# A change to a kernel

A Trainium2 kernel in raw Bass. Each change is traced through the code before it is run; then its result is given, and at the end why.

## The inputs

From the reference program:

~~~python
kernel_name = 'mk_recurrent_d1_jaxref_r8_e7a584'
_drawn_inputs = setup_inputs
def setup_inputs(seed: int=0):
    np.random.seed(seed)
    _w = jnp.asarray
    def _L0_attn_setup():
        import jax, jax.numpy as jnp
        import numpy as np
        DIM = 512
        N_HEADS = 32
        HEAD_DIM = DIM // N_HEADS
        key = jax.random.key(seed)
        k0, k1, k2, k3, k4 = jax.random.split(key, 5)
        B, T = (2, 256)
        x = jax.random.normal(k0, (B, T, DIM), dtype=jnp.float32)
        s = 1.0 / np.sqrt(DIM)
        wq = jax.random.normal(k1, (DIM, DIM), dtype=jnp.float32) * s
        wk = jax.random.normal(k2, (DIM, HEAD_DIM), dtype=jnp.float32) * s
        wv = jax.random.normal(k3, (DIM, HEAD_DIM), dtype=jnp.float32) * s
        wo = jax.random.normal(k4, (DIM, DIM), dtype=jnp.float32) * s
        return {'x': x, 'wq': wq, 'wk': wk, 'wv': wv, 'wo': wo}
    _L0_attn_in = _L0_attn_setup()
    def _L0_ffn_setup():
        import jax, jax.numpy as jnp
        import numpy as np
        THRESHOLD = 3.0
        def _ste_quant_rows(a):
            scale = jnp.max(jnp.abs(a), axis=-1, keepdims=True) / 127.0
            scale = jnp.maximum(scale, 1e-08)
            q = jnp.clip(jnp.round(a / scale), -127.0, 127.0) * scale
            return a + jax.lax.stop_gradient(q - a)
        def _linear8bit(x, W, b):
            col_max = jnp.max(jnp.abs(x), axis=tuple(range(x.ndim - 1)))
            outlier = col_max > THRESHOLD
            x_in = jnp.where(outlier, 0.0, x)
            x_out = jnp.where(outlier, x, 0.0)
            y = _ste_quant_rows(x_in) @ _ste_quant_rows(W).T
            y = y + x_out @ W.T + b
            return y
        key = jax.random.key(seed)
        k1, k2, k3, k4, k5 = jax.random.split(key, 5)
        dim1, dim2 = (512, 2048)
        x = jax.random.normal(k1, (4, 256, dim1), dtype=jnp.float32)
        W1 = jax.random.normal(k2, (dim2, dim1), dtype=jnp.float32) * 0.02
        b1 = jax.random.normal(k3, (dim2,), dtype=jnp.float32) * 0.01
        W2 = jax.random.normal(k4, (dim1, dim2), dtype=jnp.float32) * 0.02
        b2 = jax.random.normal(k5, (dim1,), dtype=jnp.float32) * 0.01
        return {'x': x, 'W1': W1, 'b1': b1, 'W2': W2, 'b2': b2}
    _L0_ffn_in = _L0_ffn_setup()
    _d = {'L0_attn_x': _L0_attn_in['x'], 'L0_attn_wq': _L0_attn_in['wq'], 'L0_attn_wk': _L0_attn_in['wk'], 'L0_attn_wv': _L0_attn_in['wv'], 'L0_attn_wo': _L0_attn_in['wo'], 'L0_ffn_W1': _L0_ffn_in['W1'], 'L0_ffn_b1': _L0_ffn_in['b1'], 'L0_ffn_W2': _L0_ffn_in['W2'], 'L0_ffn_b2': _L0_ffn_in['b2']}
    _x0 = _d['L0_attn_x']
    _d['L0_attn_x'] = jax.random.normal(jax.random.fold_in(jax.random.key(seed), 1), (4, 512, 512), dtype=_x0.dtype)
    del _x0
    return _d
def setup_inputs(seed=0):
    import zlib
    import numpy as np
    out = dict(_drawn_inputs(seed))
    spreads = {}
    factors = {'L0_ffn_b1': 64.0, 'L0_ffn_b2': 62.185}
    for name, (base, spread) in spreads.items():
        noise = np.random.default_rng([zlib.crc32(name.encode()), seed]).standard_normal(out[name].shape)
        drawn = base * np.exp(spread * noise) if base else spread * noise
        out[name] = jnp.asarray(drawn.astype(out[name].dtype))
    for name, factor in factors.items():
        out[name] = (out[name] * factor).astype(out[name].dtype)
    return out
~~~

## The kernel

This version passes the check below. Parts that the changes do not touch are left out, as marked.

~~~python
from contextlib import ExitStack
import concourse.bass as bass
from concourse import mybir
ALU = mybir.AluOpType
ACT = mybir.ActivationFunctionType
AX_X = mybir.AxisListType.X
F32 = mybir.dt.float32
F32R = mybir.dt.float32r
BF16 = mybir.dt.bfloat16
P = 128
BANK = 512
LN_EPS = 1e-5
# ... lines 13 to 17 left out
def block_layernorm_attention_ffn(nc, x, wq, wk, wv, wo, W1, b1, W2, b2, out):
    B, T, D = x.shape
# ... lines 20 to 22 left out
    N = B * T
    KT = D // P
    NT = N // P
    QT = T // P
    FT = F // P
# ... lines 28 to 30 left out
    assert T == BANK and D == BANK and HD == 16 and H * HD == D
# ... lines 32 to 36 left out
    SPILL = 7
    h_d = nc.dram_tensor("h_scratch", (SPILL, P, N), F32, kind="Internal").ap()
    w2t_d = nc.dram_tensor("w2t_scratch", (FT, P, D), F32, kind="Internal").ap()
    with ExitStack() as whole:
# ... lines 41 to 45 left out
        ps = whole.enter_context(nc.psum_tensor("ps", [P, 8, BANK], F32))
# ... lines 47 to 67 left out
        def fill_spare(i):
            spare = slice(6 * HD, P)
# ... lines 70 to 80 left out
        xth = [sp_(f"xth{i}", [P, KT, BANK], F32R) for i in range(2)]
        xtl = [sp_(f"xtl{i}", [P, KT, BANK], F32R) for i in range(2)]
# ... lines 83 to 120 left out
        def stack_queries(sp, u):
            b, f = divmod(u, KT)
            tok = slice(T * b, T * (b + 1))
            for hp in range(NPAIR):
                src = slice(2 * HD * hp, 2 * HD * (hp + 1))
# ... lines 126 to 140 left out
        def rows_of(g):
            return slice(QT * (g % 2), QT * (g % 2 + 1))
        with nc.Block() as block:
# ... lines 144 to 231 left out
            def _(act):
# ... lines 233 to 236 left out
                def high(use, dst):
                    n = a_at[use]
                    act.wait_ge(s_pa, n + 1)
                    nc.scalar.copy(dst, ps[:, n % 8, :]).then_inc(s_pah, 1)
                deviation(0)
                act.wait_ge(s_wload["wkv"], 16 * 7)
                nc.scalar.copy(wkvh[:, :, :], wkv_in[:, :, :]).then_inc(s_wh, 1)
                act.wait_ge(s_wload["wq"], 16)
                nc.scalar.copy(wqh[:, :, :], wq_in).then_inc(s_wh, 1)
                for kind, g, k in a_order:
# ... lines 247 to 252 left out
                    if kind == "kv":
# ... lines 254 to 257 left out
                        nc.scalar.copy(kvf, ps[:, n % 8, :])
                        nc.scalar.copy(kvh.bitcast(F32R), ps[:, n % 8, :]).then_inc(s_pah, 1)
                    if kind == "q":
                        high(("q", g, k), big_h[:, k, T * g:T * (g + 1)])
                    if kind == "b1":
                        act.wait_ge(s_wload["wo"], 16)
                        nc.scalar.copy(woh[:, :, :], wo_in).then_inc(s_wh, 1)
            @block.vector
            def _(dve):
# ... lines 267 to 271 left out
                def layernorm(g):
                    r = slice(QT * g, QT * (g + 1))
# ... lines 274 to 357 left out
            def _(pe):
# ... lines 359 to 372 left out
                for kind, g, k in a_order:
# ... lines 374 to 388 left out
                    if kind == "q":
                        if g == 0 and k == 0:
                            pe.wait_ge(s_wl, 2)
                        c = slice(P * k, P * (k + 1))
# ... lines 393 to 413 left out
        NP_ = NPAIR * sum(T - P * k for k in range(QT))
        probs = [sa(f"probs{p}", [P, NP_]) for p in range(2)]
        P_OFF = [NPAIR * sum(T - P * j for j in range(k)) for k in range(QT)]
# ... lines 417 to 499 left out
        def projected(g, after=0):
# ... lines 501 to 512 left out
        def tail_tile(g, after=0):
# ... lines 514 to 531 left out
        with nc.Block() as block:
            def evict(act, b, j):
# ... lines 534 to 538 left out
                nc.scalar.copy(projected_rows(i), ps[:, bank_of(("o", b, j)), :]).then_inc(s_ob, 1)
# ... lines 540 to 650 left out
            def _(act):
                for g in range(STEPS):
# ... lines 653 to 665 left out
                    if u >= 0:
                        act.wait_ge(s_d2, 3 * (u + 1))
                        nc.scalar.copy(attended(big_h, u),
# ... lines 669 to 673 left out
                    if maximized(g, MAX_AT + 1) >= 0:
# ... lines 675 to 679 left out
                        nc.scalar.copy(mhl[:, :], ps[0:2 * HPF, MISCB, :]).then_inc(s_mh, 1)
# ... lines 681 to 684 left out
                    if i >= 0:
                        act.wait_ge(s_tt, i + 1)
                        nc.scalar.copy(big_h[:, :, P * i:P * (i + 1)],
# ... lines 688 to 774 left out
            def _(pe):
                def max_piece(u, c):
# ... lines 777 to 785 left out
                    for qt, own, p0, npar in PIECES[m]:
                        rows = slice(0, P if own else 6 * HD)
                        keys = slice(P * qt, P * qt + P) if own else slice(0, P * qt)
# ... lines 789 to 831 left out
                def project(b, j, k):
# ... lines 833 to 838 left out
                    c = slice(P * j, P * (j + 1))
# ... lines 840 to 861 left out
                            pv(unit_at(g, at), p, group)
                    if maximized(g, MAX_AT) >= 0:
                        maxima(maximized(g, MAX_AT))
                    if projected(g)[0] >= 0:
                        project(*projected(g))
                    i = tail_tile(g)
                    if i >= 0:
                        pe.wait_ge(s_tr[i % 2], 16 * (i // 2 + 1))
                        if i < NMAX:
                            pe.wait_ge(s_red, CH * U)
                        else:
                            pe.wait_ge(s_xlo, i - NMAX + 1)
                        for k in range(KT):
                            last = nc.tensor.transpose(ps[:, MAXB[i % NMAX], P * k:P * (k + 1)],
                                                       tail_rows[:, i % 2, P * k:P * (k + 1)], ident[:, :])
                        last.then_inc(s_tt, 1)
        attn_ctx.close()
        ffn = ExitStack()
        sf = sb_in(ffn)
        ON = FT - SPILL
        h_on = sf("h_on", [P, ON, N])
        absmax = sf("absmax", [P, N])
        w2_scale = sf("w2_scale", [P, KT])
        magic2 = sf("magic2", [P, FT])
        am2 = sf("am2", [P, NT])
        h_scale = sf("h_scale", [P, NT])
        h_rec = sf("h_rec", [P, NT])
        w1n_0 = sf("w1n0", [P, D])
        w2n = sf("w2n", [P, F])
        habs = sf("habs", [P, N])
        one = ExitStack()
        s1 = sb_in(one)
        NC = N // BANK
        xe = [ob[:, i, :] for i in range(2)]
        w1n = [w1n_0, s1("w1n1", [P, D])]
        w1t = [w1t_0, s1("w1t_second", [P, D])]
        w1h = [s1(f"w1h{i}", [P, KT, P], F32R) for i in range(2)]
        w1l = [s1(f"w1l{i}", [P, KT, P], F32R) for i in range(2)]
# ... lines 900 to 905 stand in the diff
        s_w2n = sem("w2_loaded")
        s_w2st = sem("w2_scale_step")
        s_w2s = sem("w2_scaled")
        s_aux = sem("aux_full")
        s_w1hi = sem("w1_high")
        s_w1lo = sem("w1_low")
        s_w2ev = sem("w2_evicted")
        s_w2st_d = [sem(f"w2_stored{i}") for i in range(2)]
        s_hb = sem("h_full")
        s_he = sem("h_evicted")
        s_hst = [sem(f"h_stored{i}") for i in range(2)]
        s_cm = sem("feature_max_step")
        s_c2 = sem("feature_magic_ready")
        s_ab = sem("h_abs_ready")
        s_acc = sem("absmax_step")
        s_t2 = sem("absmax_transposed")
        def w2_chunk(f):
            return 1 if f else NC - 1
        def late_x(f, c):
            return range(EARLY + 2 * c - 2, EARLY + 2 * c) if f == 0 and c in (1, 2) else ()
        aux = [("w1", 0)]
        for f in range(FT):
            for c in range(NC):
                aux += [("x", i) for i in late_x(f, c)]
                if c == w2_chunk(f):
                    aux.append(("w2", f))
                if c == 2 and f + 1 < FT:
                    aux.append(("w1", f + 1))
        aux_at = {use: n for n, use in enumerate(aux)}
        one.close()
        two = ExitStack()
        s2 = sb_in(two)
        HALF = N // 2
        rec_row, w2_row = w2n, w1n_0
        b2_row = s2("b2_row", [P, D])
        hq = [habs[:, HALF * i:HALF * (i + 1)] for i in range(2)]
        hl_ = [s2(f"hload{i}", [P, HALF]) for i in range(2)]
        w2f = [ob[:, i, :] for i in range(2)]
# ... lines 944 to 947 left out
        RB = KT
        hqh = [big_h[:, i, 0:HALF] for i in range(RB)]
        hql = [big_l[:, i, 0:HALF] for i in range(RB)]
        w2h = [big_h[:, i, HALF:HALF + D] for i in range(RB)]
        w2l = [big_l[:, i, HALF:HALF + D] for i in range(RB)]
        HT = HALF // P
        ab4 = absmax[:, :].rearrange("p (i d) -> p i d", i=4)
        yb = [ab4[:, i, :] for i in range(4)] + [yb2[:, i, :] for i in range(4)]
        assert len(yb) == HT
        ORDER = list(range(SPILL, FT)) + list(range(SPILL))
        M2 = 2 * FT
        loads = [m for m in range(M2) if ORDER[m % FT] < SPILL]
        load_at = {m: n for n, m in enumerate(loads)}
        s_b2 = sem("b2_loaded")
        s_sc = sem("token_scale_step")
        s_bc = sem("broadcast_full")
        s_rr = sem("broadcast_evicted")
        s_rm2 = sem("first_rows_scaled")
        s_r1 = sem("first_rows_rounded")
        s_r2 = sem("first_rows_high")
        s_r3 = sem("first_rows_low")
        s_w2f = [sem(f"w2f_loaded{i}") for i in range(2)]
        s_hl = [sem(f"hload_loaded{i}") for i in range(2)]
        s_q1 = sem("h_scaled")
        s_q2 = sem("h_rounded")
        s_q3 = sem("h_high")
        s_q4 = sem("h_low")
        s_v2 = sem("w2_rounded")
        s_v3 = sem("w2_high2")
        s_v4 = sem("w2_low2")
        s_mm = sem("round_multiplied")
        s_sum = sem("sums_complete")
        s_y1 = sem("y_scaled")
        s_y2 = sem("y_biased")
        s_y3 = sem("y_biased_by_vector")
        s_g = sem("gate_ready")
        s_sol = [sem(f"attended_loaded{i}") for i in range(LB)]
        s_late = [sem(f"late_rows_loaded{i}") for i in range(HT)]
        s_gz = sem("gated")
        s_z = sem("residual_added")
# ... lines 988 to 994 stand in the diff
            return h_on[:, i - HT, 0:D], h_on[:, i - HT, D:2 * D]
        def round_multiplied(engine, m):
            hf, kk = divmod(m, FT)
            if kk == FT - 1:
                engine.wait_ge(s_sum, HT * (hf + 1))
            else:
                engine.wait_ge(s_mm, (FT - 1) * hf + kk + 1)
        with nc.Block() as block:
            def abs_h(act, f):
                act.wait_ge(s_c2, 2 * (f + 1))
                if f:
                    act.wait_ge(s_acc, f + 1)
                nc.scalar.activation(habs[:, :], h_tile(f), ACT.Abs, scale=inl2[:, f:f + 1]).then_inc(s_ab, 1)
            def h_tile(f):
                return hs[f % 2][:, :] if f < SPILL else h_on[:, f - SPILL, :]
            @block.sync
            def _(sp):
                def load_x(i):
                    if i < EARLY + 2:
                        sp.wait_ge(s_obs[(i - EARLY) % 2], 16 * (NT // 2 - 1))
                    else:
                        sp.wait_ge(s_aux, aux_at[("x", i - 2)] + 1)
                    sp.dma_start(xe[(i - EARLY) % 2], xe_d[P * i:P * (i + 1), :]).then_inc(s_xel[(i - EARLY) % 2], 16)
                def load_w1(f):
# ... lines 1019 to 1024 stand in the diff
                load_w1(2)
                sp.dma_start(w2n[:, :], W2[0:P, :]).then_inc(s_w2n, 16)
                for i in range(EARLY + 2, NT):
                    load_x(i)
# ... lines 1029 to 1034 stand in the diff
                                 w2e[f % 2][:, :].rearrange("p (q o) -> p q o", q=KT)).then_inc(s_w2st_d[f % 2], 16)
                    if part == KT - 1 and j + 1 < KT:
                        sp.dma_start(w2n[:, :], W2[P * (j + 1):P * (j + 2), :]).then_inc(s_w2n, 16)
                    if f < SPILL:
                        sp.wait_ge(s_he, NC * (f + 1))
                        sp.dma_start(h_d[f, :, :], hs[f % 2][:, :]).then_inc(s_hst[f % 2], 16)
# ... lines 1041 to 1050 stand in the diff
                    if n >= 2:
                        sp.wait_ge(s_q1, loads[n - 2])
                    sp.dma_start(hl_[n % 2][:, :], h_d[ORDER[kk], :, HALF * hf:HALF * (hf + 1)]
                                 ).then_inc(s_hl[n % 2], 16)
                def load_last(i):
                    if LB <= i < HT:
                        sp.wait_ge(s_z, i - LB + 1)
                    if i == HT:
                        sp.wait_ge(s_q1, FT + ON - 1)
                    loaded = s_sol[i % LB] if i < HT else s_late[i - HT]
                    so_to, x_to = partners(i)
                    sp.dma_start(so_to, so_d[P * i:P * (i + 1), :]).then_inc(loaded, 16)
                    sp.dma_start(x_to, x_rows[P * i:P * (i + 1), :]).then_inc(loaded, 16)
# ... lines 1064 to 1073 stand in the diff
                for i in range(2):
                    sp.wait_ge(s_obs[i], 16 * (NT // 2 - 1))
                for i in range(LB):
                    load_last(i)
                for m in range(M2):
                    if m in load_at and load_at[m] + 2 < len(loads):
                        load_h(load_at[m] + 2)
                    if m + 2 < M2:
                        load_w2(m + 2)
                    i = m - FT - 4
                    if 0 <= i < HT:
                        store(i)
                        if i + LB < HT:
                            load_last(i + LB)
                    if FT + ON <= m:
                        for i in range(HT + (m - FT - ON) * HT // SPILL, HT + (m - FT - ON + 1) * HT // SPILL):
                            load_last(i)
                for i in range(HT, NT):
                    store(i)
                for i in range(HT):
                    sp.wait_ge(s_out[i], 16 * NT // HT)
            @block.gpsimd
            def _(pool):
                nc.gpsimd.memset(absmax[:, :], 0.0).then_inc(s_acc, 1)
                def round_w1(f):
                    pool.wait_ge(s_w1m, f + 1)
                    nc.gpsimd.tensor_tensor(w1t[f % 2][:, :], w1t[f % 2][:, :], magic_row[:, :],
                                            ALU.subtract).then_inc(s_w1r, 1)
                for f in range(FT):
                    if f + 1 < FT:
                        round_w1(f + 1)
                pool.wait_ge(s_b2, 16)
                def bias(i):
                    pool.wait_ge(s_y1, i + 1)
                    nc.gpsimd.tensor_tensor(yb[i % HT], yb[i % HT], b2_row[:, :], ALU.add).then_inc(s_y2, 1)
                def residual(i):
                    pool.wait_ge(s_gz, i + 1)
                    nc.gpsimd.tensor_tensor(yb[i % HT], yb[i % HT], partners(i)[1],
                                            ALU.add).then_inc(s_z, 1)
                for i in range(NT):
                    if i not in BIAS_BY_DVE:
                        bias(i)
                    if i % HT:
                        residual(i - 1)
                    if i % HT == HT - 1:
# ... lines 1119 to 1124 stand in the diff
                    if f >= 2:
                        act.wait_ge(s_hb, NC * (f - 1))
                    nc.scalar.copy(w1h[f % 2][:, :, :].rearrange("p k f -> p (k f)"),
                                   ps[:, 4 + n % 4, :]).then_inc(s_w1hi, 1)
                def high_x(i):
                    n = aux_at[("x", i)]
                    act.wait_ge(s_aux, n + 1)
                    nc.scalar.copy(big_h[:, :, P * i:P * (i + 1)],
                                   ps[:, 4 + n % 4, :].rearrange("p (k t) -> p k t", k=KT)).then_inc(s_xh, 1)
                high_w1(0)
                for f in range(FT):
                    for c in range(NC):
                        for i in late_x(f, c):
                            high_x(i)
                        if c == w2_chunk(f):
                            n = aux_at[("w2", f)]
                            act.wait_ge(s_aux, n + 1)
                            if f >= 2:
                                act.wait_ge(s_w2st_d[f % 2], 16 * (f // 2))
                            nc.scalar.copy(w2e[f % 2][:, :], ps[:, 4 + n % 4, :]).then_inc(s_w2ev, 1)
                        act.wait_ge(s_hb, NC * f + c + 1)
                        if c == 0 and 2 <= f < SPILL:
                            act.wait_ge(s_hst[f % 2], 16 * (f // 2))
                            act.wait_ge(s_cm, f - 1)
                        nc.scalar.activation(h_tile(f)[:, BANK * c:BANK * (c + 1)], ps[:, c, :], ACT.Identity,
                                             bias=b1_col[:, f:f + 1], scale=w1_scale[:, f:f + 1]).then_inc(s_he, 1)
                        if c == (0 if f == FT - 1 else 1) and f:
                            abs_h(act, f - 1)
                        if c == 2 and f + 1 < FT:
                            high_w1(f + 1)
# ... lines 1155 to 1188 stand in the diff
                        silu(m - FT - 2)
                for i in range(HT, NT):
                    silu(i)
            @block.vector
            def _(dve):
                def scale_w1(f):
                    dve.wait_ge(s_w1n[f % 2], 16 * (f // 2 + 1))
                    nc.vector.tensor_reduce(cst[:, 0:1], w1n[f % 2][:, :], AX_X, ALU.max,
                                            apply_absolute_value=True).then_inc(s_w1st, 1)
                    dve.wait_ge(s_w1st, 3 * f + 1)
                    nc.vector.tensor_scalar(w1_scale[:, f:f + 1], cst[:, 0:1], 1.0 / QMAX, SCALE_MIN, ALU.mult,
                                            ALU.max).then_inc(s_w1st, 1)
                    dve.wait_ge(s_w1st, 3 * f + 2)
                    nc.vector.reciprocal(cst[:, 1:2], w1_scale[:, f:f + 1]).then_inc(s_w1st, 1)
                    dve.wait_ge(s_w1st, 3 * f + 3)
                    if f >= 2:
                        dve.wait_ge(s_aux, aux_at[("w1", f - 2)] + 1)
                    nc.vector.scalar_tensor_tensor(out=w1t[f % 2][:, :], in0=w1n[f % 2][:, :], scalar=cst[:, 1:2],
                                                   in1=magic_row[:, :], op0=ALU.mult, op1=ALU.add).then_inc(s_w1m, 1)
                def low_w1(f):
                    n = aux_at[("w1", f)]
                    dve.wait_ge(s_w1hi, f + 1)
                    nc.vector.tensor_tensor(w1l[f % 2][:, :, :].rearrange("p k f -> p (k f)"), ps[:, 4 + n % 4, :],
                                            w1h[f % 2][:, :, :].rearrange("p k f -> p (k f)").bitcast(F32),
                                            ALU.subtract).then_inc(s_w1lo, 1)
                def low_x(i):
                    n = aux_at[("x", i)]
                    dve.wait_ge(s_xh, i + 1)
                    nc.vector.tensor_tensor(big_l[:, :, P * i:P * (i + 1)],
                                            ps[:, 4 + n % 4, :].rearrange("p (k t) -> p k t", k=KT),
                                            big_h[:, :, P * i:P * (i + 1)].bitcast(F32),
                                            ALU.subtract).then_inc(s_xlo, 1)
                def scale_w2(j):
                    dve.wait_ge(s_w2n, 16 * (j + 1))
                    nc.vector.tensor_reduce(cst[:, 2:3], w2n[:, :], AX_X, ALU.max,
                                            apply_absolute_value=True).then_inc(s_w2st, 1)
                    dve.wait_ge(s_w2st, 3 * j + 1)
                    nc.vector.tensor_scalar(w2_scale[:, j:j + 1], cst[:, 2:3], 1.0 / QMAX, SCALE_MIN, ALU.mult,
# ... lines 1227 to 1231 left out
                def feature_max(f):
                    dve.wait_ge(s_he, NC * (f + 1))
                    nc.vector.tensor_reduce(inl2[:, f:f + 1], h_tile(f), AX_X, ALU.max,
                                            apply_absolute_value=True).then_inc(s_cm, 1)
                    dve.wait_ge(s_cm, f + 1)
                    nc.vector.tensor_scalar(magic2[:, f:f + 1], inl2[:, f:f + 1], THRESHOLD, MAGIC, ALU.is_le,
                                            ALU.mult).then_inc(s_c2, 1)
                    nc.vector.tensor_scalar(inl2[:, f:f + 1], inl2[:, f:f + 1], THRESHOLD, None,
                                            ALU.is_le).then_inc(s_c2, 1)
                def accumulate_max(f):
                    dve.wait_ge(s_ab, f + 1)
                    dve.wait_ge(s_acc, f + 1)
                    nc.vector.tensor_tensor(absmax[:, :], absmax[:, :], habs[:, :], ALU.max).then_inc(s_acc, 1)
                def token_scales(g):
                    r = slice(QT * g, QT * (g + 1))
                    dve.wait_ge(s_t2, g + 1)
                    nc.vector.tensor_reduce(am2[:, r], ps[:, 4 + g, :].rearrange("p (j f) -> p j f", j=QT), AX_X,
                                            ALU.max).then_inc(s_sc, 1)
                    dve.wait_ge(s_sc, 3 * g + 1)
                    nc.vector.tensor_scalar(h_scale[:, r], am2[:, r], 1.0 / QMAX, SCALE_MIN, ALU.mult,
                                            ALU.max).then_inc(s_sc, 1)
                    dve.wait_ge(s_sc, 3 * g + 2)
                    nc.vector.reciprocal(h_rec[:, r], h_scale[:, r]).then_inc(s_sc, 1)
                def quantize_w2(m):
                    f = ORDER[m % FT]
                    dve.wait_ge(s_w2f[m % 2], 16 * (m // 2 + 1))
                    if m >= 2:
                        dve.wait_ge(s_v4, m - 1)
                    nc.vector.tensor_scalar(w2f[m % 2], w2f[m % 2], magic2[:, f:f + 1],
                                            magic2[:, f:f + 1], ALU.add, ALU.subtract).then_inc(s_v2, 1)
                def quantize_h(m):
                    hf, kk = divmod(m, FT)
                    f = ORDER[kk]
                    t = slice(HALF * hf, HALF * (hf + 1))
# ... lines 1266 to 1271 left out
                    if m == FT:
                        dve.wait_ge(s_rr, NC + 1)
                    if m == 2:
                        dve.wait_ge(s_r3, NC // 2)
                    if m > 2:
                        dve.wait_ge(s_q4, m - 2)
                    nc.vector.tensor_tensor(hq[m % 2], src, rec_row[:, t], ALU.mult).then_inc(s_q1, 1)
                    dve.wait_ge(s_q1, m)
                    nc.vector.tensor_scalar(hq[m % 2], hq[m % 2], magic2[:, f:f + 1],
                                            magic2[:, f:f + 1], ALU.add, ALU.subtract).then_inc(s_q2, 1)
                def low_w2(m):
                    dve.wait_ge(s_v3, m + 1)
                    nc.vector.tensor_tensor(w2l[m % RB], w2f[m % 2], w2h[m % RB].bitcast(F32),
                                            ALU.subtract).then_inc(s_v4, 1)
                def low_h(m):
                    dve.wait_ge(s_q3, m)
                    nc.vector.tensor_tensor(hql[m % RB], hq[m % 2], hqh[m % RB].bitcast(F32),
                                            ALU.subtract).then_inc(s_q4, 1)
                def scale_rows(c):
                    dve.wait_ge(s_rr, c + 2)
                    r = slice(BANK * c, BANK * (c + 1))
                    nc.vector.tensor_tensor(hq[0][:, r], h_on[:, 0, r], rec_row[:, r], ALU.mult).then_inc(s_rm2, 1)
                def round_rows(c):
                    dve.wait_ge(s_rm2, c + 1)
                    r = slice(BANK * c, BANK * (c + 1))
                    nc.vector.tensor_scalar(hq[0][:, r], hq[0][:, r], magic2[:, SPILL:SPILL + 1],
                                            magic2[:, SPILL:SPILL + 1], ALU.add, ALU.subtract).then_inc(s_r1, 1)
                def low_rows(c):
                    dve.wait_ge(s_r2, c + 1)
                    r = slice(BANK * c, BANK * (c + 1))
                    nc.vector.tensor_tensor(hql[0][:, r], hq[0][:, r], hqh[0][:, r].bitcast(F32),
                                            ALU.subtract).then_inc(s_r3, 1)
                def take(i):
                    if i == 0:
                        dve.wait_ge(s_rr, NC + 1)
                    dve.wait_ge(s_sum, i + 1)
                    if i >= HT:
                        dve.wait_ge(s_out[i % HT], 16)
                    nc.vector.scalar_tensor_tensor(out=yb[i % HT], in0=ps[:, i % HT, :],
                                                   scalar=h_scale[:, i:i + 1], in1=w2_row[:, :],
                                                   op0=ALU.mult, op1=ALU.mult).then_inc(s_y1, 1)
                def add_bias(i):
                    dve.wait_ge(s_y1, i + 1)
                    nc.vector.tensor_tensor(yb[i % HT], yb[i % HT], b2_row[:, :], ALU.add).then_inc(s_y3, 1)
                def gate(i):
                    dve.wait_ge(s_g, i + 1)
                    if i < HT:
                        dve.wait_ge(s_sol[i % LB], 32 * (i // LB + 1))
                    else:
                        dve.wait_ge(s_late[i - HT], 32)
                    nc.vector.tensor_tensor(yb[i % HT], yb[i % HT], partners(i)[0],
                                            ALU.mult).then_inc(s_gz, 1)
                low_w1(0)
                scale_w1(1)
                scale_w2(0)
                for f in range(FT):
                    if f == 0:
                        for i in range(EARLY, NT):
                            low_x(i)
                    if f:
                        feature_max(f - 1)
                    if f + 2 < FT:
                        scale_w1(f + 2)
                    if f + 1 < FT:
                        low_w1(f + 1)
                    if f % KT == KT - 1 and f + 1 < FT:
                        scale_w2((f + 1) // KT)
                    if f:
                        accumulate_max(f - 1)
                f = FT - 1
# ... lines 1342 to 1349 stand in the diff
                                            ALU.max, apply_absolute_value=True).then_inc(s_cm, 1)
                dve.wait_ge(s_cm, f + NC)
                nc.vector.tensor_reduce(inl2[:, f:f + 1], cmax[:, :], AX_X, ALU.max).then_inc(s_cm, 1)
                dve.wait_ge(s_cm, f + NC + 1)
                nc.vector.tensor_scalar(magic2[:, f:f + 1], inl2[:, f:f + 1], THRESHOLD, MAGIC, ALU.is_le,
                                        ALU.mult).then_inc(s_c2, 1)
                nc.vector.tensor_scalar(inl2[:, f:f + 1], inl2[:, f:f + 1], THRESHOLD, None,
                                        ALU.is_le).then_inc(s_c2, 1)
# ... lines 1358 to 1384 stand in the diff
                            take(i)
                    if 0 <= m - FT - 3 < HT:
                        gate(m - FT - 3)
                dve.wait_ge(s_b2, 16)
                take(HT)
                for i in range(HT + 1, NT):
                    take(i)
                    if i in BIAS_BY_DVE:
                        add_bias(i)
                    if i > HT + 1:
                        gate(i - 2)
                gate(NT - 2)
                gate(NT - 1)
            @block.tensor
            def _(pe):
                def aux_bank(use):
                    n = aux_at[use]
                    if n >= 4:
                        kind, i = aux[n - 4]
                        pe.wait_ge({"x": s_xlo, "w1": s_w1lo, "w2": s_w2ev}[kind], i + 1)
                    return ps[:, 4 + n % 4, :]
                def transpose_x(i):
                    dst = aux_bank(("x", i))
                    pe.wait_ge(s_xel[(i - EARLY) % 2], 16 * ((i - EARLY) // 2 + 1))
                    for k in range(KT):
                        last = nc.tensor.transpose(dst[:, P * k:P * (k + 1)], xe[(i - EARLY) % 2][:, P * k:P * (k + 1)],
                                                   ident[:, :])
                    last.then_inc(s_aux, 1)
                def transpose_w1(f):
                    dst = aux_bank(("w1", f))
                    pe.wait_ge(s_w1r, f + 1)
                    for k in range(KT):
                        last = nc.tensor.transpose(dst[:, P * k:P * (k + 1)], w1t[f % 2][:, P * k:P * (k + 1)],
                                                   ident[:, :])
                    last.then_inc(s_aux, 1)
                def transpose_w2(f):
                    j, part = divmod(f, KT)
                    dst = aux_bank(("w2", f))
                    pe.wait_ge(s_w2s, j + 1)
                    for q in range(KT):
                        c = P * (KT * part + q)
                        last = nc.tensor.transpose(dst[:, P * q:P * (q + 1)], w2n[:, c:c + P], ident[:, :])
                    last.then_inc(s_aux, 1)
                def spread(src, bank):
                    for j in range(QT):
                        last = nc.tensor.matmul(ps[:, bank, P * j:P * (j + 1)], src[:, j:j + 1].broadcast_to([P, P]),
                                                ident[:, :], start=True, stop=True)
                    last.then_inc(s_bc, 1)
                transpose_w1(0)
                for f in range(FT):
                    pe.wait_ge(s_w1lo, f + 1)
                    for c in range(NC):
                        for i in late_x(f, c):
                            transpose_x(i)
                        if c == w2_chunk(f):
                            transpose_w2(f)
                        if c == 2 and f + 1 < FT:
                            transpose_w1(f + 1)
                        if f == 0:
                            pe.wait_ge(s_xlo, QT * (c + 1))
                        if f:
                            pe.wait_ge(s_he, NC * (f - 1) + c + 1)
                        t = slice(BANK * c, BANK * (c + 1))
                        dst = ps[:, c, :]
                        for k in range(KT):
                            nc.tensor.matmul(dst, w1h[f % 2][:, k, :], big_h[:, k, t], start=(k == 0), stop=False)
                            nc.tensor.matmul(dst, w1h[f % 2][:, k, :], big_l[:, k, t], start=False, stop=False)
                            last = nc.tensor.matmul(dst, w1l[f % 2][:, k, :], big_h[:, k, t], start=False,
                                                    stop=(k == KT - 1))
                        last.then_inc(s_hb, 1)
                pe.wait_ge(s_he, NC * FT)
# ... lines 1456 to 1467 stand in the diff
                    nc.tensor.matmul(ps[:, i, :], hqh[m % RB][:, t], w2h[m % RB], start=(kk == 0), stop=False)
                    nc.tensor.matmul(ps[:, i, :], hqh[m % RB][:, t], w2l[m % RB], start=False, stop=False)
                    return nc.tensor.matmul(ps[:, i, :], hql[m % RB][:, t], w2h[m % RB], start=False,
                                            stop=(kk == FT - 1))
                def ready(m):
                    pe.wait_ge(s_v4, m + 1)
                    pe.wait_ge(s_q4, m)
                def spread_scales(g):
                    pe.wait_ge(s_sc, 3 * g + 3)
# ... lines 1477 to 1489 stand in the diff
                    elif i >= QT:
                        pe.wait_ge(s_sc, 3 * (i - QT) + 1)
                    last = multiply(0, i)
                last.then_inc(s_mm, 1)
                for m in range(1, M2 - TOGETHER):
                    hf, kk = divmod(m, FT)
                    ready(m)
                    for i in range(HT):
                        if hf and kk == 0:
                            pe.wait_ge(s_y1, i + 1)
                        last = multiply(m, i)
                        if kk == FT - 1:
                            last.then_inc(s_sum, 1)
                    if kk < FT - 1:
                        last.then_inc(s_mm, 1)
                for n in range(HT + AHEAD * (TOGETHER - 1)):
                    for r in range(TOGETHER):
                        m, i = M2 - TOGETHER + r, n - AHEAD * r
                        if i == 0:
                            ready(m)
                        if 0 <= i < HT:
                            last = multiply(m, i)
                            if r == TOGETHER - 1:
                                last.then_inc(s_sum, 1)
        two.close()
        ffn.close()
_INS = ["L0_attn_x", "L0_attn_wq", "L0_attn_wk", "L0_attn_wv", "L0_attn_wo", "L0_ffn_W1", "L0_ffn_b1",
        "L0_ffn_W2", "L0_ffn_b2"]
_OUTS = [((4, 512, 512), "float32")]
def kernel(**inputs):
    import numpy as _np
    import concourse.bacc as _bacc
    from concourse import mybir as _mybir
    from concourse.bass_utils import run_bass_kernel_spmd as _run
    nc = _bacc.Bacc("TRN2", target_bir_lowering=False, num_devices=1)
    arrays, args = {}, []
    for name in _INS:
        a = _np.ascontiguousarray(inputs[name])
# ... lines 1528 to 1536 left out
~~~

## The check

Each version is built for the chip and then run in the instruction-level simulator with its race detector on. The run must end, and the outputs must be finite and agree with the reference within bounds. A version can fail by a data race, a semaphore race, a deadlock, NaN or inf, wrong values, a read of memory that it has not written, or a refusal by the build. The simulator fills memory that was never written with NaN and refuses most reads of bytes that still belong to an earlier tile. The race detector takes semaphore waits and drains, with what follows from them, as order. Queue order serves between TensorE's matmuls and transposes, except in the row-tile case below; on another engine it does not order a compute instruction's write after an earlier compute instruction's read, whatever the distance. It also counts as data races, when nothing orders them, two engines on one PSUM bank and 32-partition quadrant, reads included; two matmuls from different row tiles of one tiling mode into one bank and quadrant; and two Pool instructions in which different Q7 cores both read or both write the same 16 partitions, the cores being counted from each operand's start partition. A wait on an engine's compute instruction covers its earlier compute instructions. Most reads of SBUF or PSUM bytes last written under another tensor's name are refused, padding included.

## Change 1, to the kernel above

~~~diff
--- before.py
+++ after.py
@@ -900,6 +900,7 @@
         w2e = [s1(f"w2e{i}", [P, D]) for i in range(2)]
         hs = [s1(f"hs{i}", [P, N]) for i in range(2)]
         cst = s1("cst", [P, 4])
+        last_abs = hs[0]
         inl2 = s1("inl2", [P, FT])
         cmax = s1("cmax", [P, NC])
         s_xel = [sem(f"xe_loaded{i}") for i in range(2)]
@@ -988,7 +989,7 @@
         s_out = [sem(f"out_stored{i}") for i in range(HT)]
         BIAS_BY_DVE = (HT + 1, HT + 3, HT + 5, HT + 6, HT + 7)
         TOGETHER, AHEAD = 3, 1
-        REC_BANK = (0, 1, 4, 5)
+        REC_BANK = (0, 1, 6, 7)
         def partners(i):
             if i < HT:
                 return sob[i % LB][:, :], xb[i % LB][:, :]
@@ -1019,6 +1020,10 @@
                     if f >= 2:
                         sp.wait_ge(s_w1m, f - 1)
                     sp.dma_start(w1n[f % 2][:, :], W1[P * f:P * (f + 1), :]).then_inc(s_w1n[f % 2], 16)
+                def load_w2(m):
+                    if m >= 2:
+                        sp.wait_ge(s_v4, m - 1)
+                    sp.dma_start(w2f[m % 2], w2t_d[ORDER[m % FT], :, :]).then_inc(s_w2f[m % 2], 16)
                 load_x(EARLY)
                 load_x(EARLY + 1)
                 load_w1(1)
@@ -1029,6 +1034,10 @@
                 for f in range(FT):
                     if f + 3 < FT:
                         load_w1(f + 3)
+                    if f == FT - 1:
+                        for i in range(2):
+                            sp.wait_ge(s_w2st_d[1 - i], 16 * (FT // 2 - 1 + i))
+                            load_w2(i)
                     j, part = divmod(f, KT)
                     sp.wait_ge(s_w2ev, f + 1)
                     sp.dma_start(w2t_d[KT * part:KT * (part + 1), :, P * j:P * (j + 1)].rearrange("q p o -> p q o"),
@@ -1041,10 +1050,6 @@
                 for i in range(2):
                     sp.wait_ge(s_w2st_d[i], 16 * FT // 2)
                     sp.wait_ge(s_hst[i], 16 * ((SPILL + 1 - i) // 2))
-                def load_w2(m):
-                    if m >= 2:
-                        sp.wait_ge(s_v4, m - 1)
-                    sp.dma_start(w2f[m % 2], w2t_d[ORDER[m % FT], :, :]).then_inc(s_w2f[m % 2], 16)
                 def load_h(n):
                     m = loads[n]
                     hf, kk = divmod(m, FT)
@@ -1064,10 +1069,9 @@
                 def store(i):
                     sp.wait_ge(s_z, i + 1)
                     sp.dma_start(out_rows[P * i:P * (i + 1), :], yb[i % HT]).then_inc(s_out[i % HT], 16)
-                load_w2(0)
-                load_w2(1)
                 sp.wait_ge(s_hb, NC * FT)
                 sp.wait_ge(s_he, NC * FT)
+                sp.wait_ge(s_acc, FT + NC)
                 load_h(0)
                 load_h(1)
                 sp.dma_start(b2_row[:, :], b2.rearrange("(o n) -> o n", o=1).broadcast_to([P, D])).then_inc(s_b2, 16)
@@ -1119,6 +1123,18 @@
                         residual(i)
             @block.scalar
             def _(act):
+                def silu(i):
+                    done = sum(j in BIAS_BY_DVE for j in range(i + 1))
+                    if i in BIAS_BY_DVE:
+                        act.wait_ge(s_y3, done)
+                    else:
+                        act.wait_ge(s_y2, i + 1 - done)
+                    nc.scalar.activation(yb[i % HT], yb[i % HT], ACT.Silu).then_inc(s_g, 1)
+                def high_w2(m):
+                    act.wait_ge(s_v2, m + 1)
+                    if m >= RB:
+                        round_multiplied(act, m - RB)
+                    nc.scalar.copy(w2h[m % RB], w2f[m % 2]).then_inc(s_v3, 1)
                 def high_w1(f):
                     n = aux_at[("w1", f)]
                     act.wait_ge(s_aux, n + 1)
@@ -1155,34 +1171,29 @@
                         if f == FT - 1:
                             t = slice(BANK * c, BANK * (c + 1))
                             act.wait_ge(s_he, NC * f + c + 1)
-                            if c == 0:
-                                act.wait_ge(s_acc, f + 1)
-                            nc.scalar.activation(habs[:, t], h_tile(f)[:, t], ACT.Abs).then_inc(s_ab, 1)
-                def silu(i):
-                    done = sum(j in BIAS_BY_DVE for j in range(i + 1))
-                    if i in BIAS_BY_DVE:
-                        act.wait_ge(s_y3, done)
-                    else:
-                        act.wait_ge(s_y2, i + 1 - done)
-                    nc.scalar.activation(yb[i % HT], yb[i % HT], ACT.Silu).then_inc(s_g, 1)
-                def high_w2(m):
-                    act.wait_ge(s_v2, m + 1)
-                    if m >= RB:
-                        round_multiplied(act, m - RB)
-                    nc.scalar.copy(w2h[m % RB], w2f[m % 2]).then_inc(s_v3, 1)
+                            if c == NC - 1:
+                                high_w2(0)
+                            nc.scalar.activation(last_abs[:, t], h_tile(f)[:, t], ACT.Abs).then_inc(s_ab, 1)
                 act.wait_ge(s_bc, 1)
                 nc.scalar.copy(w2_row[:, :], ps[:, 0, :]).then_inc(s_rr, 1)
-                high_w2(0)
-                for g in range(NC):
+                def copy_rec(g):
                     act.wait_ge(s_bc, g + 2)
                     nc.scalar.copy(rec_row[:, BANK * g:BANK * (g + 1)], ps[:, REC_BANK[g], :]).then_inc(s_rr, 1)
-                    if g < NC // 2:
-                        r = slice(BANK * g, BANK * (g + 1))
-                        act.wait_ge(s_r1, g + 1)
-                        nc.scalar.copy(hqh[0][:, r], hq[0][:, r]).then_inc(s_r2, 1)
+                def high_rows(c):
+                    r = slice(BANK * c, BANK * (c + 1))
+                    act.wait_ge(s_r1, c + 1)
+                    nc.scalar.copy(hqh[0][:, r], hq[0][:, r]).then_inc(s_r2, 1)
+                high_w2(1)
+                copy_rec(0)
+                copy_rec(1)
+                high_rows(0)
+                high_rows(1)
+                copy_rec(2)
+                copy_rec(3)
                 for m in range(M2):
+                    if m > 1:
+                        high_w2(m)
                     if m:
-                        high_w2(m)
                         act.wait_ge(s_q2, m)
                         nc.scalar.copy(hqh[m % RB], hq[m % 2]).then_inc(s_q3, 1)
                     if 0 <= m - FT - 2 < HT:
@@ -1342,8 +1353,10 @@
                 def take_last(c):
                     t = slice(BANK * c, BANK * (c + 1))
                     dve.wait_ge(s_ab, f + c + 1)
-                    nc.vector.scalar_tensor_tensor(out=absmax[:, t], in0=habs[:, t], scalar=inl2[:, f:f + 1],
+                    nc.vector.scalar_tensor_tensor(out=absmax[:, t], in0=last_abs[:, t], scalar=inl2[:, f:f + 1],
                                                    in1=absmax[:, t], op0=ALU.mult, op1=ALU.max).then_inc(s_acc, 1)
+                quantize_w2(0)
+                quantize_w2(1)
                 for c in range(NC):
                     dve.wait_ge(s_he, NC * f + c + 1)
                     nc.vector.tensor_reduce(cmax[:, c:c + 1], h_tile(f)[:, BANK * c:BANK * (c + 1)], AX_X,
@@ -1358,27 +1371,29 @@
                 dve.wait_ge(s_c2, 2 * (f + 1))
                 dve.wait_ge(s_acc, f + 1)
                 take_last(0)
+                low_w2(0)
+                token_scales(0)
                 take_last(1)
-                quantize_w2(0)
                 take_last(2)
-                token_scales(0)
-                take_last(3)
                 token_scales(1)
-                low_w2(0)
                 scale_rows(0)
                 round_rows(0)
                 scale_rows(1)
                 low_rows(0)
                 round_rows(1)
+                take_last(3)
                 token_scales(2)
                 low_rows(1)
                 token_scales(3)
+                low_w2(1)
                 for m in range(M2):
                     if m + 1 < M2:
                         quantize_h(m + 1)
-                        quantize_w2(m + 1)
+                        if m:
+                            quantize_w2(m + 1)
+                    if m > 1:
+                        low_w2(m)
                     if m:
-                        low_w2(m)
                         low_h(m)
                     if m == FT:
                         for i in range(HT):
@@ -1456,12 +1471,13 @@
                 spread(w2_scale, 0)
                 for kind, i in aux[-4:]:
                     pe.wait_ge({"x": s_xlo, "w1": s_w1lo, "w2": s_w2ev}[kind], i + 1)
-                for c in range(NC):
+                def transpose_max(c):
                     pe.wait_ge(s_acc, FT + c + 1)
                     for j in range(QT):
                         t = BANK * c + P * j
                         last = nc.tensor.transpose(ps[:, 4 + c, P * j:P * (j + 1)], absmax[:, t:t + P], ident[:, :])
                     last.then_inc(s_t2, 1)
+                transpose_max(0)
                 def multiply(m, i):
                     kk = m % FT
                     t = slice(P * i, P * (i + 1))
@@ -1477,13 +1493,18 @@
                     spread(h_rec[:, QT * g:QT * (g + 1)], REC_BANK[g])
                 pe.wait_ge(s_rr, 1)
                 spread_scales(0)
+                transpose_max(1)
+                transpose_max(2)
                 spread_scales(1)
                 pe.wait_ge(s_v4, 1)
                 for i in range(HT):
                     if i % QT == 0:
                         pe.wait_ge(s_r3, i // QT + 1)
+                    if i == QT - 1:
+                        transpose_max(3)
                     if i == QT:
                         spread_scales(2)
+                    if i == QT + 1:
                         spread_scales(3)
                     if i in REC_BANK:
                         pe.wait_ge(s_rr, REC_BANK.index(i) + 2)
~~~

### Trace

1. Hunks in order.
 - 900: `last_abs = hs[0]`, a new use of an existing tensor.
 - 988: `REC_BANK` changes from (0,1,4,5) to (0,1,6,7).
 - 1019/1029/1041/1064: `load_w2` moves. Loads 0 and 1 are issued at f = 15 behind `s_w2st_d` waits, and `sp.wait_ge(s_acc, FT + NC)` comes before `load_h(0)`.
 - 1119/1155: ACT's helpers move, `high_w2(0)` runs at f = 15, c = 3, and Abs writes `last_abs`. The `s_acc` wait goes. Row copies are reordered.
 - 1342/1358: DVE reads `last_abs`, quantizes W2 rounds 0 and 1 early, and reorders the scale steps.
 - 1456/1477: PE splits the absmax transposes and moves `spread_scales`.

 Sizes: N=2048, FT=16, NC=4, SPILL=7, HT=8, QT=4, RB=4.

2. Do the early W2 loads read finished DRAM? ORDER[0] = 7, whose rows come from part 1, f = 1, 5, 9, 13. The wait for i=0 is `s_w2st_d[1] >= 112`, seven odd stores, f = 1..13. Only those are issued by then, so the count is full. ORDER[1] = 8 comes from f = 2, 6, 10, 14. The wait `s_w2st_d[0] >= 128` is eight even stores, 0..14. Store 15 writes slabs 12..15, disjoint from both.

3. Is the destination `ob` free? PE's last `xe` transpose is in f = 0. SP has passed `s_w2ev >= 15`, which follows PE's w2 transpose 14, and a wait on a PE instruction covers its earlier ones. The older attention stores from `ob` are waited in `load_x`, ahead of both placements.

4. Does `high_w2(0)` overwrite x still in use? It writes `big_h[:, 0, 1024:1536]`, read by the c=2 matmuls of f = 15. ACT reaches it at c=3 after `act.wait_ge(s_hb, NC * f + c + 1)` = 64, the last group. `low_w2(0)` writes `big_l` after `s_v3 >= 1`, which follows that wait. `high_w2(1)` is later still. These are ordered.

5. Are the constants ready for `quantize_w2(0)` and `(1)`? They read magic2 columns 7 and 8. DVE passed `s_ab >= 15` in `accumulate_max(14)`, and ACT's `abs_h(14)` waited `s_c2 >= 30`. ACT's `high_w2(0)` needs `s_v2 >= 1`, issued before DVE's cmax loop, and DVE gets there after `abs_h(14)` at f = 15, c = 0. No cycle arises.

6. The new write: `nc.scalar.activation(last_abs[:, t], ...)` at f = 15, c = 0..3, into hs[0]. Who used hs[0] before? ACT wrote h for f = 0, 2, 4, 6. DVE read it in `feature_max(6)`; `abs_h(6)` waited `s_c2`. ACT itself read it in `abs_h(6)`, whose result reached DVE; `abs_h(14)` waits `s_acc >= 15`, past `accumulate_max(6)`. Those readers are ordered.

7. There is one more reader: `sp.dma_start(h_d[f, :, :], hs[f % 2][:, :]).then_inc(s_hst[f % 2], 16)` at f = 6. It is the fourth store on `s_hst[0]`, so completion is 64. ACT's waits are under `if c == 0 and 2 <= f < SPILL`, with values 16, 32 and 48 on `s_hst[0]` at f = 2, 4 and 6. The last covers stores 0, 2 and 4 only. The value 64 is awaited by SP in `sp.wait_ge(s_hst[i], 16 * ((SPILL + 1 - i) // 2))`, after the whole f loop.

8. Could another chain carry that completion to ACT? At f = 15 ACT waits `s_w2st_d[1] >= 112`, `s_aux`, `s_hb`, `s_he`, within `abs_h(14)` `s_c2` and `s_acc`, and within `high_w2(0)` `s_v2`. The w2 store completions belong to later DMAs from SP. The Trainium skill's DMA page says completion is not FIFO per issuing engine and that placing DMAs on the same queue is no substitute for the completion semaphore. SP's `s_he >= 28` gives the start of store 6, not its end. SP's new early waits at f = 15 name `s_w2st_d` only. The removed `act.wait_ge(s_acc, f + 1)` would not name the store either. So the DMA read of hs[0] and ACT's write at f = 15 have no semaphore between them. Before the change Abs went to `habs`, which no DMA reads, so this exposure is new.

9. Is the tail of `last_abs` safe? hs belongs to the closed region, so stage-two tensors can share its bytes. SP's added `s_acc >= 20` follows `take_last(3)` and stands before `load_h`, `b2_row` and every `load_last`. DVE's read itself waits `s_ab >= 16 + c`. That end is closed.

10. `scale_rows(0)` now writes habs columns before `take_last(3)`. The last reader of habs is `accumulate_max(14)`, and DVE waits `s_acc >= 16` after it. Since take_last reads hs[0], no clash follows.

11. PE banks: `transpose_max(c)` uses bank 4+c. `spread_scales(2)` into bank 6 waits `s_sc >= 9`, after DVE's reduction of that bank; g=3 into bank 7 waits 12. In round 0, i = 0 and 1 wait `s_rr` 2 and 3, i = 6 and 7 wait 4 and 5, while i = 4 and 5 wait `s_sc` 1 and 4. All banks are released before `multiply`.

12. Deadlock walk. PE: transpose 0 (`s_acc` 17), spread 0 (`s_sc` 3), transposes 1 and 2 (`s_acc` 18, 19), spread 1 (`s_sc` 6). DVE supplies take 0, scales 0, take 1, take 2, scales 1 in that order. ACT's `high_w2(1)` needs `s_v2 >= 2`, already given, then copies recs 0 and 1 and rows 0 and 1. DVE's take 3 allows PE's transpose 3 at i = 3, whose earlier multiplies need only `s_v4 >= 1`, `s_r3 >= 1` and `s_rr` 3. `token_scales(3)` then gets `s_t2 >= 4`, and spreads 2 and 3 follow at i = 4 and 5. `low_w2(1)` has `s_v3 >= 2`. It progresses.

13. Round loops: DVE at m=1 runs `quantize_w2(2)` with `s_v4 >= 1` and the load of `w2f[0]`, which SP issues after `s_v4 >= 1`. ACT at m=2 runs `high_w2(2)` on `s_v2 >= 3`. Each round is quantized, copied and lowered once, so the counts stay consistent.

14. Weighing: values, order of progress and bank use hold up. The one open pair is the f = 6 spill DMA reading hs[0] against ACT's Abs writes at f = 15. In time the DMA would be long finished, so values would be right, but no wait proves it. A data race report is forecast; the remaining doubt is whether the detector lets a later store's completion on the SP queue stand for the earlier one.

Verdict before the run: it fails with a data race (chance of passing: 24 in 100).

### Result

The version passed the check.

## Why change 1 passed

A near version deadlocked:

~~~text
DeadlockException: Deadlock detected!
simulate(): machine quiescent with 44 timeline(s) still parked — deadlock:
  core 0 I-7232: parked on SemWait { wait: SyncWait { sync_type: semaphore, id: 199, ant_name: Some("absmax_step"), wait_mode: sem_ge_imm, wait_value: Some(21), wait_reg: None }, receive_overhead_ns: 0 }
  core 0 I-7433: parked on SemWait { wait: SyncWait { sync_type: semaphore, id: 201, ant_name: Some("b2_loaded"), wait_mode: sem_ge_imm, wait_value: Some(16), wait_reg: None }, receive_overhead_ns: 8 }
[cut]
~~~

From that version to this one:

~~~diff
--- before.py
+++ after.py
@@ -1072,5 +1072,5 @@
                 sp.wait_ge(s_hb, NC * FT)
                 sp.wait_ge(s_he, NC * FT)
-                sp.wait_ge(s_acc, FT + NC + 1)
+                sp.wait_ge(s_acc, FT + NC)
                 load_h(0)
                 load_h(1)
~~~

The easiest break is the new wait `sp.wait_ge(s_acc, FT + NC)`. Its count is exact: one increment from the memset, fifteen from `accumulate_max(0)` to `accumulate_max(14)`, and four from `take_last`, which makes 20. It holds SP's loads of h, `b2_row` and the later tiles until the last read of `last_abs`; only `load_w2(0)` and `load_w2(1)`, which write `ob`, go earlier. The near version asks for `FT + NC + 1`, or 21, which nothing supplies. I-7232 parks on `absmax_step` at 21, and the `b2_row` load behind it is never issued. I-7433, likely Pool's `s_b2` wait, parks on `b2_loaded` at 16; DVE's own `s_b2` wait stands after rounds whose loads SP never issues.

The other risk is the f = 6 spill DMA, which reads `hs[0]` before ACT's Abs writes there. ACT's f = 14 wait, `act.wait_ge(s_w2st_d[f % 2], 16 * (f // 2))`, asks for 112. That needs all seven even W2 stores, f = 0 to 12. Store 12 follows the spill on SP's queue. Both have 128 partitions outermost, so both use 16 engines. The DMA page says that within one queue of an engine, a later descriptor's completion guarantees that an earlier one has finished reading. That this is also how the detector orders the pair is likely, since the run shows only a pass.

On a chip. No chip run of this version is shown, and a pass in the simulator leaves that open.

The trace in hindsight. Step 8 went wrong. It says that ACT and the spill "have no semaphore between them", and it leans on "completion is not FIFO per issuing engine". It did not ask whether the page's exception applied. The page's warning concerns a later DMA on fewer engines, and a dependent DMA that reads earlier writes. Here the earlier DMA's read is what matters, and both DMAs use all 16 engines. The printed `w2e` store with its p-outermost pattern, the `h_d` store after it in the loop, and ACT's wait at f = 14 show the order.

Step 8 also cites ACT's 112 on `s_w2st_d[1]` at f = 15. That wait stands at c = 1, after the first Abs at c = 0, so it cannot cover that write; the f = 14 wait comes before it.

Step 9 is right that 20 follows `take_last(3)`, but it never adds up the increments to show that 20 is also the most that can arrive.

To carry over. When a compute write reuses a buffer that an earlier DMA read, look for a full completion wait on a later DMA of the same queue that uses every engine of the first; such a wait covers the read. For an added wait on the final count, sum every increment.
